# A change to a kernel

A Trainium2 kernel in raw Bass. Each change is traced through the code before it is run; then its result is given, and at the end why.

## The inputs

From the reference program:

~~~python
kernel_name = 'mk_vit_tower_postln_d1_tok_img768_r4_80e2cc'
~~~

The reference program's inputs, by name, type and shape:

~~~text
x: float32 [32, 3, 96, 96]
L0_tok_W: float32 [192, 768]
L0_tok_b: float32 [192]
L0_attn_qv_w: float32 [192, 384]
L0_attn_k_w: float32 [192, 192]
L0_attn_proj_w: float32 [192, 192]
L0_attn_proj_b: float32 [192]
L0_attn_ln_g: float32 [192]
L0_attn_ln_b: float32 [192]
L0_attn_fc1_w: float32 [192, 48]
L0_attn_fc1_b: float32 [48]
L0_attn_fc2_w: float32 [48, 24]
L0_attn_fc2_b: float32 [24]
L0_ffn_ln1_g: float32 [192]
L0_ffn_ln1_b: float32 [192]
L0_ffn_qkv_w: float32 [192, 576]
L0_ffn_qkv_b: float32 [576]
L0_ffn_proj_w: float32 [192, 192]
L0_ffn_proj_b: float32 [192]
L0_ffn_ln2_g: float32 [192]
L0_ffn_ln2_b: float32 [192]
L0_ffn_gate_w: float32 [192, 8]
L0_ffn_w1: float32 [8, 192, 768]
L0_ffn_b1: float32 [8, 768]
L0_ffn_w2: float32 [8, 768, 192]
L0_ffn_b2: float32 [8, 192]
~~~

## The kernel

This version passes the check below. Parts that the changes do not touch are left out, as marked.

~~~python
from contextlib import ExitStack
import concourse.bass as bass
from concourse import mybir
ALU = mybir.AluOpType
ACT = mybir.ActivationFunctionType
F32 = mybir.dt.float32
F16 = mybir.dt.float16
I32, U32 = mybir.dt.int32, mybir.dt.uint32
BF16 = mybir.dt.bfloat16
AX_X = mybir.AxisListType.X
B, N, C = 32, 36, 192
NREF = 10
BM = B - NREF
HEADS, HD = 12, 16
JB = 3
T = JB * N
NT = -(-B // JB)
NTOK = NT * T
MT = -(-BM // JB)
KF = 6
HF = C // 2
E1, E2 = C // 4, C // 8
STEPS = 3
EXP, HID = 8, 768
HJ = HID // 128
EPS = 1e-5
SCALE = float(HD) ** -0.5
COS_EPS = 1e-8
FIRST_REF = BM * N - (MT - 1) * T
LAST = B * N - (NT - 1) * T
CHUNKS = [(0, 4), (4, 4), (8, 3)]
P = 128
W = C + 2
CAP = -(-B * N // P) * P
NTILE = 2 * B * N // P + EXP - 1
RING, YB = 6, 3
ZEROS = [(z, min(NT, EXP * CAP // 96 - z)) for z in range(0, EXP * CAP // 96, NT)]
PASSES = ((0, 0), (0, 1), (1, 0))
PIECES = 3 + 3 * EXP
BAR = 2.0 ** 15
V_TOKB, V_APB, V_ALG, V_ALB, V_FPB = range(5)
G_DIFF, G_LN1, G_LN2 = range(3)
def vit_kernel(nc, d, out):
    with ExitStack() as ctx:
        def sb(name, shape, dt=F32):
            return ctx.enter_context(nc.sbuf_tensor(name, shape, dt))
        def sem(name):
            return ctx.enter_context(nc.semaphore(name))
        bank = [ctx.enter_context(nc.psum_tensor(f"bank{i}", [128, 512], F32)) for i in range(8)]
# ... lines 50 to 70 left out
        b1 = sb("b1", [128, EXP, HJ])
        ident = sb("ident", [P, P])
        sel = sb("sel", [T, 2, T])
        colm = sb("colm", [HF, JB, T])
        rowm = sb("rowm", [T, 4])
        bdm = sb("bdm", [HF, 2, HF])
        route = sb("route", [P, 64])
        rank = sb("rank", [T, 2, P])
        h_all = sb("h", [P, NT, C])
        h = h_all[0:T]
        hT_all = sb("hT", [P, 2, NTOK])
        hT = hT_all[0:HF]
        e1T = sb("e1T", [E1, NTOK])
# ... lines 84 to 95 left out
        spare = xT[:].rearrange("p t k n -> p (t k n)")
# ... lines 97 to 107 left out
        stats = sb("stats", [P, 2, 6])
        mv = sb("mv", [P, 4, 2])
        veps = sb("veps", [P, 1])
        nhalf = sb("nhalf", [P, 1])
# ... lines 112 to 116 left out
        x1 = sb("x1", [T, 2, C])
        def at(place, n, rows, dt=F32):
            v = spare[0:rows, place:place + (n if dt == F32 else n // 2)]
            return v if dt == F32 else v.bitcast(dt)
# ... lines 121 to 137 left out
        base = h
        row = sb("row", [T, NT, W + 1])
        eid = route[:, 0:2 * EXP].rearrange("p (a e) -> p a e", a=2)
        eoff = route[:, 16:24]
        tok2 = route[0:T, 24:24 + NT]
        beyond = route[0:T, 35:36]
        place_p = route[:, 36:37]
        turns = route[:, 38:38 + NTILE]
        best = sb("best", [T, NT, EXP])
        best_at = sb("best_at", [T, EXP], U32)
        mm8 = sb("mm8", [T, 2, 2, EXP])
        chosen = sb("chosen", [T, 2, EXP])
        taken = sb("taken", [P, EXP])
        pos = sb("pos", [T, EXP])
        pick = sb("pick", [T, 2, EXP])
        to = sb("to", [T, 2])
        dst = sb("dst", [T, NT, 2], U32)
        vv = sb("vv", [T, 4, NT])
# ... lines 156 to 158 left out
        ones8 = sb("ones8", [P, EXP])
        wk = sb("wk", [P, 2, EXP])
        reached = sb("reached", [P, NTILE, EXP + 1])
        own = sb("own", [P, NTILE, EXP])
        prod = sb("prod", [P, NTILE, EXP])
        of = sb("of", [P, 3, NTILE])
        exp_i = sb("exp_i", [1, NTILE], I32)
        row_i = sb("row_i", [1, NTILE], I32)
        valid = sb("valid", [P, NTILE], U32)
        goes = sb("goes", [P, 2], U32)
        ydst = sb("ydst", [P, NTILE], U32)
        xsrt = spare[:, 0:NTILE * W].rearrange("p (i w) -> p i w", i=NTILE)
        hidf = spare[:, NTILE * W:NTILE * W + 2 * HID].rearrange("p (b n) -> p b n", b=2)
        x32 = spare[0:HF, NTILE * W + 2 * HID:NTILE * W + 2 * HID + 4 * P].rearrange("p (b k n) -> p b k n", b=2, k=2)
        xh, xl = sb("xh", [HF, 2, 2, P], F16), sb("xl", [HF, 2, 2, P], BF16)
        parts = xs_all[:].rearrange("p t c -> p (t c)")
        hidh = parts[:, 0:HID].bitcast(F16).rearrange("p (b j n) -> p b j n", b=2, j=HJ)
        hidl = parts[:, HID:2 * HID].bitcast(BF16).rearrange("p (b j n) -> p b j n", b=2, j=HJ)
        ysb = qkbm[:].rearrange("p a g t -> p (a g t)")[:, 0:YB * C].rearrange("p (b c) -> p b c", b=YB)
        b2 = hT_all[:].rearrange("p k n -> p (k n)")[:, 0:EXP * C].rearrange("p (e c) -> p e c", e=EXP)
        yab = spare[0:T, 0:NT * 2 * C].rearrange("p (t k c) -> p t k c", t=NT, k=2)
        srt_dram = nc.dram_tensor("srt_dram", [EXP * CAP, W], F32, kind="Internal").ap()
        y_dram = nc.dram_tensor("y_dram", [2 * NTOK, C], F32, kind="Internal").ap()
        SCR = MT
        scratch = nc.dram_tensor("scratch", [SCR, JB * HEADS * N * HD], F32, kind="Internal").ap()
# ... lines 184 to 189 left out
        srt_in = [sem(f"srt_in{b}") for b in range(RING)]
        y_stored = [sem(f"y_stored{b}") for b in range(YB)]
        yab_in = [sem(f"yab_in{t}") for t in range(NT)]
        o_stored = [sem(f"o_stored{i}") for i in range(2)]
        oc_loaded = [sem(f"oc_loaded{i}") for i in range(4)]
        S = {}
        for name in ("tok_psum h_ready hT_psum hT_ready e1_psum e1_ready ex_psum sq_ready nrm_ready "
                     "exn_ready rb_psum cos_ready th_ready k_psum k_ready g_psum g_ready wqg_psum wqg_ready "
                     "xs_ready hm_ready scaled xT_psum xT_ready qT_psum qv_psum qp_ready vm_ready qTm_ready r_psum rm_ready o_psum "
                     "o_ready ocT_psum ocT_ready y_psum y_read var_ready std_ready pool_chain "
                     "fb_psum fb_ready ones_ready x1_ready h1_ready x1T_psum x1T_ready x1h_ready qk_psum qk_ready v_psum v_ready vl_ready qkh_ready qkl_ready x1l_ready aol_ready vbh_ready "
                     "s_psum nmax_ready p_exp pT_psum pTh_ready pTl_ready ao_psum ao_ready aoT_psum aoT_ready pr_psum "
                     "res_ready hb_ready base_ready xn_ready xnT_psum xnT_ready "
                     "lg_psum gex_in gex_ready chosen_ready rank_psum taken_ready dst_ready zeros_ready zeroed row_stored exp_ready place_ready "
                     "b2_in srtT_psum srtT_ready xh_ready xl_ready hid_psum hid_ready hidh_ready hidl_ready y_tile_psum y_ready ydst_ready "
                     "high_ready low_ready out_ready out_stored dve_chain").split():
            S[name] = sem(name)
        block = ctx.enter_context(nc.Block())
        NI = STEPS * MT
        def turn_of(q):
            return 3 + q // 2 if q < 6 else q
        def hid_turn(i, j):
            return i * (HJ // 2) + j // 2
        def hid_block(i, j):
            return bank[2 + hid_turn(i, j) % 4][:, (j % 2) * P:(j % 2 + 1) * P]
        def weights(q, low):
            if q < 2:
                return wqk[low][:, q].rearrange("p k c -> p (k c)"), stage[q % 4][0:HF, 0:4 * C]
            if q == 2:
                return wvp[low][:].rearrange("p a k c -> p (a k c)"), stage[q % 4][0:HF, 0:4 * C]
            e, k = (q - 3) // 3, q % 3
            if k < 2:
                return (w1h, w1l)[low][:, e, k, :], stage[q % 4][0:HF, 0:HID]
            return (w2h, w2l)[low][:, e].rearrange("p j c -> p (j c)"), stage[q % 4]
        EARLY = ["vecs", "fc1", "fc1b", "fc2", "fc2b", "ident", "sel", "rowm", "kw", "wqT", "bdm"]
        DIFF = ["wq", "wqv", "colm", "wpa", "gains"]
        FFN = ["vbb", "qkbm", "gate", "b1", "route", "rank"]
# ... lines 227 to 230 left out
        def _(sp):
# ... lines 232 to 243 left out
            for i in range(NI + 1):
# ... lines 245 to 256 left out
                for q in range(PIECES):
# ... lines 258 to 262 left out
                    if q >= 4:
                        sp.wait_ge(S["low_ready"], q - 3)
                    e, k = q // 3 - 1, q % 3
                    if e < 0:
                        sp.dma_start(stage[q % 4][0:HF, 0:4 * C], d["wqkvp"][q]).then_inc(piece_in[q % 4], 16)
                    elif k < 2:
                        sp.dma_start(stage[q % 4][0:HF, 0:HID], d["w1"][e, :, k]).then_inc(piece_in[q % 4], 16)
                    else:
                        sp.dma_start(stage[q % 4], d["w2"][e]).then_inc(piece_in[q % 4], 16)
            sp.wait_ge(S["lg_psum"], NT)
            sp.dma_start(b2, d["b2"]).then_inc(S["b2_in"], 16)
            sp.wait_ge(S["place_ready"], 1)
            sp.wait_ge(S["row_stored"], 16 * 2 * NT)
            for i in range(NTILE):
                place = sp.value_load(row_i[0:1, i:i + 1], min_val=0, max_val=EXP * CAP - P)
                if i >= RING:
                    sp.wait_ge(S["srtT_psum"], i - RING + 1)
                sp.dma_start(xsrt[:, i], srt_dram[bass.ds(place, P)]).then_inc(srt_in[i % RING], 16)
            for b in range(YB):
                sp.wait_ge(y_stored[b], 16 * len(range(b, NTILE, YB)))
            for t in range(NT):
                n = T if t < NT - 1 else LAST
                sp.dma_start(yab[0:n, t].rearrange("p k c -> p (k c)"),
                             y_dram[2 * t * T:2 * (t * T + n)].rearrange("(p k) c -> p (k c)", k=2)).then_inc(yab_in[t], 16)
            out_tiles = out.rearrange("b n c -> (b n) c")
            for t in range(NT):
                n = T if t < NT - 1 else LAST
                sp.wait_ge(S["out_ready"], t + 1)
                sp.dma_start(out_tiles[t * T:t * T + n], yab[0:n, t, 0]).then_inc(S["out_stored"], 16)
            sp.wait_ge(S["out_stored"], 16 * NT)
        @block.tensor
        def _(pe):
            def mm(o, l, r, start=True, stop=True):
                return nc.tensor.matmul(o, l, r, start=start, stop=stop)
            def turn(o, i):
                for f in range(2):
                    last = nc.tensor.transpose(o[:, f, :], i[:, f * HF:(f + 1) * HF], ident[0:T, 0:T])
                return last
            def halves(b):
                return bank[b][0:HF, 0:2 * T].rearrange("p (f t) -> p f t", f=2)
            halves2 = bank[0][0:HF, 2 * T:4 * T].rearrange("p (f t) -> p f t", f=2)
            def split_mm(o, left, right):
                n = len(left) * len(PASSES)
                for m, (k, (a, b)) in enumerate((k, ab) for k in range(len(left)) for ab in PASSES):
                    last = mm(o, left[k][a], right[k][b], m == 0, m == n - 1)
                return last
# ... lines 309 to 404 left out
            def to_columns(t):
                pe.wait_ge(S["x1_ready"], t + 1)
                turn(halves(0), x1[:, t % 2]).then_inc(S["x1T_psum"], 1)
# ... lines 408 to 415 left out
            def logits(t):
                pe.wait_ge(S["xnT_ready"], t + 1)
                for k in range(2):
                    last = mm(bank[7][0:T, 400:400 + EXP], xnT[:, k, t * T:(t + 1) * T], gate[:, k, :], k == 0, k == 1)
                last.then_inc(S["lg_psum"], 1)
            def ranks(t):
                mm(bank[7][0:T, 416:416 + EXP], rank[:, 0, 0:T], chosen[:, t % 2])
                mm(bank[7][:, 432:432 + EXP], rank[:, 1, :], chosen[:, t % 2]).then_inc(S["rank_psum"], 1)
            for i in range(NT + 6):
# ... lines 425 to 496 left out
                if 0 <= i - 3 < NT:
# ... lines 498 to 500 left out
                    split_mm(bank[0][0:T, 0:C], [(aoTh[:, k], aoTl[:, k]) for k in range(2)],
                             [(wvp[0][:, 1, k], wvp[1][:, 1, k]) for k in range(2)]).then_inc(S["pr_psum"], 1)
            def srtT(b):
                return bank[b][0:HF, 0:2 * P].rearrange("p (k n) -> p k n", k=2)
            def columns_of(i):
                pe.wait_ge(srt_in[i % RING], 16 * (i // RING + 1))
                if i >= 2:
                    pe.wait_ge(S["srtT_ready"], i - 1)
                for f in range(2):
                    last = nc.tensor.transpose(srtT(i % 2)[:, f, :], xsrt[:, i, f * HF:(f + 1) * HF], ident[:])
                last.then_inc(S["srtT_psum"], 1)
            def first(i, e):
                pe.wait_ge(S["xh_ready"], i + 1)
                pe.wait_ge(S["xl_ready"], i + 1)
                for j in range(HJ):
                    if j % 2 == 0 and hid_turn(i, j) >= 4:
                        pe.wait_ge(S["hid_ready"], 2 * (hid_turn(i, j) - 3))
                    o = hid_block(i, j)
                    for k in range(2):
                        high, low = (w[:, bass.ds(e, 1), k, j * P:(j + 1) * P].rearrange("p a n -> p (a n)") for w in (w1h, w1l))
                        mm(o, high, xh[:, i % 2, k], k == 0, False)
                        mm(o, high, xl[:, i % 2, k], False, False)
                        last = mm(o, low, xh[:, i % 2, k], False, k == 1)
                    if j % 2 == 1:
                        last.then_inc(S["hid_psum"], 1)
            def second(i, e):
                if i >= 2:
                    pe.wait_ge(S["y_ready"], i - 1)
                for j in range(HJ):
                    if j % 3 == 0:
                        pe.wait_ge(S["hidh_ready"], 2 * i + j // 3 + 1)
                        pe.wait_ge(S["hidl_ready"], 2 * i + j // 3 + 1)
                    high, low = (w[:, bass.ds(e, 1), j, :].rearrange("p a n -> p (a n)") for w in (w2h, w2l))
                    o = bank[6 + i % 2][:, 0:C]
                    mm(o, hidh[:, i % 2, j], high, j == 0, False)
                    mm(o, hidl[:, i % 2, j], high, False, False)
                    last = mm(o, hidh[:, i % 2, j], low, False, j == HJ - 1)
                last.then_inc(S["y_tile_psum"], 1)
            columns_of(0)
            pe.wait_ge(S["exp_ready"], 1)
            e = [None, None]
            for i in range(NTILE + 1):
                if i + 1 < NTILE:
                    columns_of(i + 1)
                if i < NTILE:
                    e[i % 2] = pe.value_load(exp_i[0:1, i:i + 1], min_val=0, max_val=EXP - 1)
                    first(i, e[i % 2])
                if i >= 1:
                    second(i - 1, e[(i - 1) % 2])
        @block.scalar
        def _(act):
            def copy(o, i):
                return nc.scalar.activation(o, i, ACT.Copy)
            def halves(b):
                return bank[b][0:HF, 0:2 * T].rearrange("p (f t) -> p f t", f=2)
            halves2 = bank[0][0:HF, 2 * T:4 * T].rearrange("p (f t) -> p f t", f=2)
# ... lines 557 to 559 left out
            for c, (t0, n) in enumerate(CHUNKS):
                act.wait_ge(S["e1_psum"], c + 1)
                nc.scalar.activation(e1T[:, t0 * T:(t0 + n) * T], bank[4 + c][0:E1, 0:n * T], ACT.Gelu, bias=fc1b[:, 0:1]).then_inc(S["e1_ready"], 1)
            act.wait_ge(S["zeros_ready"], 1)
            blank = row[0:96].rearrange("p t w -> p (t w)")
# ... lines 565 to 567 left out
            for i in range(4):
                act.wait_ge(S["k_psum"], i + 1)
                src = bank[i][0:T, 0:C]
                if i == 0:
                    nc.scalar.activation(kref[:, i, :], src, ACT.Copy, scale=rowm[:, 3:4]).then_inc(S["k_ready"], 1)
                else:
                    copy(kref[:, i, :], src).then_inc(S["k_ready"], 1)
            act.wait_ge(S["sq_ready"], 1)
            nc.scalar.activation(nrm[:], nrm[:], ACT.Sqrt).then_inc(S["nrm_ready"], 1)
            act.wait_ge(S["cos_ready"], 1)
            nc.scalar.activation(th[:], cosm[:], ACT.Tanh, scale=12.5).then_inc(S["th_ready"], 1)
            def affine(o, i, which):
                for f in range(2):
                    last = nc.scalar.activation(o[:, f], i[:, f], ACT.Identity, scale=gains[:, which, 0, f:f + 1], bias=gains[:, which, 1, f:f + 1])
                return last
            for i in range(NI + 5):
# ... lines 584 to 592 left out
                if i < NT:
                    if i < MT:
                        act.wait_ge(S["xs_ready"], i + 1)
                    nc.scalar.activation(h[:, i], h[:, i], ACT.Copy, scale=mask2[:, i:i + 1] if i < MT else 2.0).then_inc(S["hm_ready"], 1)
                for q in (q for q in range(PIECES) if turn_of(q) == i):
                    act.wait_ge(piece_in[q % 4], 16 * (q // 4 + 1))
                    if q == 0:
                        act.wait_ge(S["scaled"], 1)
                    copy(*weights(q, 0)).then_inc(S["high_ready"], 1)
                if 5 <= i < NI + 5:
                    q = i - 5
# ... lines 604 to 618 left out
                if 1 <= i <= NI:
# ... lines 620 to 623 left out
                    copy(osb[:, q % 4], bank[5][0:T, 0:C]).then_inc(S["o_ready"], 1)
            act.wait_ge(S["low_ready"], PIECES)
            def columns(t):
                act.wait_ge(S["x1T_psum"], t + 1)
                if t >= 1:
                    act.wait_ge(S["x1l_ready"], t)
                affine(x1T, halves(0), G_LN1).then_inc(S["x1T_ready"], 1)
                act.wait_ge(S["x1T_ready"], t + 1)
                if t >= 2:
                    act.wait_ge(S["v_psum"], t - 1)
                copy(x1Th[:, t % 2], x1T).then_inc(S["x1h_ready"], 1)
# ... lines 635 to 679 left out
            act.wait_ge(S["gex_in"], 1)
            nc.scalar.activation(vv[:, 1, :], vv[:, 0, :], ACT.Exp).then_inc(S["gex_ready"], 1)
            def srtT_affine(i):
                act.wait_ge(S["srtT_psum"], i + 1)
                if i >= 2:
                    act.wait_ge(S["xl_ready"], i - 1)
                affine(x32[:, i % 2], bank[i % 2][0:HF, 0:2 * P].rearrange("p (k n) -> p k n", k=2), G_LN2).then_inc(S["srtT_ready"], 1)
            srtT_affine(0)
            act.wait_ge(S["exp_ready"], 1)
            for i in range(NTILE):
                if i + 1 < NTILE:
                    srtT_affine(i + 1)
                e = act.value_load(exp_i[0:1, i:i + 1], min_val=0, max_val=EXP - 1)
                for j in range(HJ):
                    act.wait_ge(S["hid_psum"], hid_turn(i, j) + 1)
                    if i >= 2 and j == 0:
                        act.wait_ge(S["hidl_ready"], 2 * (i - 1))
                    nc.scalar.activation(hidf[:, i % 2, j * P:(j + 1) * P], hid_block(i, j), ACT.Gelu,
                                         bias=b1[:, bass.ds(e, 1), j]).then_inc(S["hid_ready"], 1)
        @block.vector
        def _(dve):
            V = nc.vector
            halves2 = bank[0][0:HF, 2 * T:4 * T].rearrange("p (f t) -> p f t", f=2)
            chain = [0]
            n_ln = [0]
            def link(ins):
                chain[0] += 1
                ins.then_inc(S["dve_chain"], 1)
                dve.wait_ge(S["dve_chain"], chain[0])
            def vec(v):
                return vecs[:, v, :]
            def moments(x):
                b = n_ln[0] % 2
                if n_ln[0] >= 2:
                    dve.wait_ge(S["var_ready"], n_ln[0] - 1)
                link(V.bn_stats(stats[0:x.shape[0], b], x))
                n_ln[0] += 1
                V.bn_aggr(mv[0:x.shape[0], (n_ln[0] - 1) % 4], stats[0:x.shape[0], b]).then_inc(S["var_ready"], 1)
                return n_ln[0] - 1
            def centred(o, x, n, r=rstd):
                rows = x.shape[0]
                return V.tensor_scalar(o, x, mv[0:rows, n % 4, 0:1], r[0:rows, n % 4:n % 4 + 1], ALU.subtract, ALU.mult)
            link(V.memset(ones8[:], 1.0))
            link(V.memset(ends[:, 0:1], 0.0))
            link(V.memset(ydst[:], 1 << 20))
            dve.wait_ge(early_in, 16 * len(EARLY))
            for t in range(NT):
                dve.wait_ge(S["tok_psum"], t + 1)
                V.tensor_tensor(h[:, t], bank[t % 2][0:T, 0:C], vec(V_TOKB), ALU.add).then_inc(S["h_ready"], 1)
# ... lines 729 to 731 left out
            link(V.tensor_tensor(exs[:], ex[:], ex[:], ALU.mult))
            V.tensor_reduce(nrm[:], exs[:], AX_X, ALU.add).then_inc(S["sq_ready"], 1)
            dve.wait_ge(S["g_psum"], 1)
            V.tensor_tensor(gbd[:], bank[2][0:HF, 0:C].rearrange("p (f c) -> p f c", f=2),
                            bdm[:, 1:2, :].broadcast_to([HF, 2, HF]), ALU.mult).then_inc(S["g_ready"], 1)
            dve.wait_ge(S["wqg_psum"], 1)
            dve.wait_ge(attn_in, 16 * len(DIFF))
# ... lines 739 to 741 left out
            link(V.reciprocal(nrm[:], nrm[:]))
            V.tensor_tensor(ex[:], ex[:], nrm[:, :, None].broadcast_to([T, NT, E2]), ALU.mult).then_inc(S["exn_ready"], 1)
            dve.wait_ge(S["rb_psum"], 1)
            dve.wait_ge(S["exn_ready"], 1)
            link(V.tensor_copy(rb[:], bank[6][0:T, 0:E2]))
            link(V.tensor_tensor(exs[:, 0:MT], ex[:, 0:MT], rb[:, None, :].broadcast_to([T, MT, E2]), ALU.mult))
            V.tensor_reduce(cosm[:], exs[:, 0:MT], AX_X, ALU.add).then_inc(S["cos_ready"], 1)
            dve.wait_ge(S["th_ready"], 1)
            link(V.tensor_scalar(mask[:], th[:], 0.5, 0.5, ALU.mult, ALU.add))
            link(V.tensor_tensor(mask[:, MT - 1:MT], mask[:, MT - 1:MT], rowm[:, 0:1], ALU.mult))
            link(V.tensor_scalar(mask2[:], mask[:], -1.0, 2.0, ALU.mult, ALU.add))
            for t in range(MT):
                V.tensor_scalar(xs[:, t], h[:, t], mask[:, t:t + 1], None, ALU.mult).then_inc(S["xs_ready"], 1)
            first = {}
            def combine(t):
                dve.wait_ge(S["hm_ready"], t + 1)
                if t < MT:
                    link(V.scalar_tensor_tensor(out=xs[:, t], in0=xs[:, t], scalar=mask[:, t:t + 1], in1=h[:, t], op0=ALU.mult, op1=ALU.add))
                first[t] = moments((xs if t < MT else h)[:, t])
            def normalise(t):
                dve.wait_ge(S["std_ready"], first[t] + 1)
                if t >= 2:
                    dve.wait_ge(S["x1T_psum"], t - 1)
                src = (xs if t < MT else h)[:, t]
                centred(x1[:, t % 2], src, first[t], rstd1).then_inc(S["x1_ready"], 1)
                centred(h1[:, t], src, first[t]).then_inc(S["h1_ready"], 1)
            turned = {}
            for i in range(NI + 6):
# ... lines 770 to 815 left out
            def columns_low(t):
                dve.wait_ge(S["x1h_ready"], t + 1)
                V.tensor_tensor(x1Tl[:, t % 2], x1T, x1Th[:, t % 2], ALU.subtract).then_inc(S["x1l_ready"], 1)
# ... lines 819 to 839 left out
            def send_to(t):
                dve.wait_ge(S["rank_psum"], t + 1)
                link(V.tensor_tensor(pos[:], bank[7][0:T, 416:416 + EXP], taken[0:T], ALU.add))
                V.tensor_tensor(taken[:], taken[:], bank[7][:, 432:432 + EXP], ALU.add).then_inc(S["taken_ready"], 1)
                link(V.tensor_tensor(pick[:], mm8[:, t % 2], pos[:, None, :].broadcast_to([T, 2, EXP]), ALU.mult))
                link(V.tensor_reduce(to[:], pick[:], AX_X, ALU.add))
                if t == NT - 1:
                    link(V.tensor_scalar(to[:], to[:], beyond, None, ALU.add))
                V.tensor_copy(dst[:, t], to[:]).then_inc(S["dst_ready"], 1)
            values = bank[7][0:T, HEADS * (HD + 1):HEADS * (HD + 1) + C]
            for i in range(NT + 6):
# ... lines 851 to 880 left out
                if second is not None:
                    dve.wait_ge(S["std_ready"], second + 1)
                    centred(row[:, t, 0:C], yb[:, t % 2], second).then_inc(S["xn_ready"], 1)
                if 1 <= i <= NT:
                    t = i - 1
# ... lines 886 to 890 left out
                if 0 <= i - 2 < NT:
# ... lines 892 to 898 left out
                    V.tensor_tensor(ao[:, t % 2].rearrange("p (u d) -> p u d", u=HEADS), heads[:, :, 0:HD],
                                    prec[:, :, None].broadcast_to([T, HEADS, HD]), ALU.mult).then_inc(S["ao_ready"], 1)
                if 0 <= i - 3 < NT:
                    t = i - 3
# ... lines 903 to 921 left out
                                 ends[:, None, :].broadcast_to([P, NTILE, EXP + 1]), ALU.is_ge))
            link(V.tensor_tensor(own[:], reached[:, :, 0:EXP], reached[:, :, 1:EXP + 1], ALU.subtract))
            def looked_up(k, v):
                link(V.tensor_tensor(prod[:], own[:], v[:, None, :].broadcast_to([P, NTILE, EXP]), ALU.mult))
                link(V.tensor_reduce(of[:, k], prod[:], AX_X, ALU.add))
            looked_up(0, eid[:, 0])
            V.tensor_copy(exp_i[:], of[0:1, 0]).then_inc(S["exp_ready"], 1)
            link(V.scalar_tensor_tensor(out=wk[:, 1], in0=ends[:, 0:EXP], scalar=-float(P), in1=eoff, op0=ALU.mult, op1=ALU.add))
            looked_up(1, wk[:, 1])
            V.scalar_tensor_tensor(out=row_i[:], in0=turns[0:1], scalar=float(P), in1=of[0:1, 1], op0=ALU.mult, op1=ALU.add).then_inc(S["place_ready"], 1)
            link(V.tensor_tensor(count[:], taken[:], eoff, ALU.subtract))
            link(V.scalar_tensor_tensor(out=count[:], in0=ends[:, 0:EXP], scalar=float(P), in1=count[:], op0=ALU.mult, op1=ALU.add))
            looked_up(2, count[:])
            link(V.scalar_tensor_tensor(out=of[:, 2], in0=turns, scalar=-float(P), in1=of[:, 2], op0=ALU.mult, op1=ALU.add))
            link(V.tensor_scalar(valid[:], of[:, 2], place_p, None, ALU.is_gt))
            V.tensor_tensor(vv[:, 0, :], best[:, :, 1], best[:, :, 0], ALU.subtract).then_inc(S["gex_in"], 1)
            dve.wait_ge(S["gex_ready"], 1)
            link(V.tensor_scalar(vv[:, 2, :], vv[:, 1, :], 1.0, None, ALU.add))
            link(V.reciprocal(vv[:, 2, :], vv[:, 2, :]))
            link(V.tensor_tensor(vv[:, 3, :], vv[:, 1, :], vv[:, 2, :], ALU.mult))
            def sorted_high(i):
                dve.wait_ge(S["srtT_ready"], i + 1)
                V.tensor_copy(xh[:, i % 2], x32[:, i % 2]).then_inc(S["xh_ready"], 1)
            def split(i):
                for a in range(2):
                    cols = slice(a * 3 * P, (a + 1) * 3 * P)
                    o = slice(a * 3, (a + 1) * 3)
                    dve.wait_ge(S["hid_ready"], HJ * i + 3 * (a + 1))
                    if i >= 2 and a == 0:
                        dve.wait_ge(S["y_tile_psum"], i - 1)
                    high = hidh[:, i % 2, o].rearrange("p j n -> p (j n)")
                    V.tensor_copy(high, hidf[:, i % 2, cols]).then_inc(S["hidh_ready"], 1)
                    dve.wait_ge(S["hidh_ready"], 2 * i + a + 1)
                    V.tensor_tensor(hidl[:, i % 2, o].rearrange("p j n -> p (j n)"), hidf[:, i % 2, cols], high, ALU.subtract).then_inc(S["hidl_ready"], 1)
            def goes_to(i):
                link(V.scalar_tensor_tensor(out=goes[:, 0:1], in0=xsrt[:, i, C + 1:C + 2], scalar=of[:, 0, i:i + 1], in1=xsrt[:, i, C:C + 1],
                                            op0=ALU.not_equal, op1=ALU.add))
                V.copy_predicated(ydst[:, i:i + 1], valid[:, i:i + 1], goes[:, 0:1]).then_inc(S["ydst_ready"], 1)
            dve.wait_ge(S["b2_in"], 16)
            sorted_high(0)
            for i in range(NTILE + 1):
                if i + 1 < NTILE:
                    sorted_high(i + 1)
                if i < NTILE:
                    dve.wait_ge(srt_in[i % RING], 16 * (i // RING + 1))
                    goes_to(i)
                    split(i)
                if i >= 1:
                    q = i - 1
                    e = dve.value_load(exp_i[0:1, q:q + 1], min_val=0, max_val=EXP - 1)
                    dve.wait_ge(S["y_tile_psum"], q + 1)
                    if q >= YB:
                        dve.wait_ge(y_stored[q % YB], 16 * (q // YB))
                    V.tensor_tensor(ysb[:, q % YB], bank[6 + q % 2][:, 0:C], b2[:, bass.ds(e, 1)].rearrange("p a c -> p (a c)"), ALU.add).then_inc(S["y_ready"], 1)
            last_n = {}
            for t in range(NT + 1):
                if t < NT:
                    n = T if t < NT - 1 else LAST
                    acc = base[0:n, t]
                    dve.wait_ge(yab_in[t], 16)
                    for k in range(2):
                        link(V.scalar_tensor_tensor(out=acc, in0=yab[0:n, t, k], scalar=vv[0:n, 2 + k, t:t + 1], in1=acc, op0=ALU.mult, op1=ALU.add))
                    last_n[t] = moments(acc)
                if t >= 1:
                    m = T if t < NT else LAST
                    k = last_n[t - 1]
                    dve.wait_ge(S["std_ready"], k + 1)
                    centred(yab[0:m, t - 1, 0], base[0:m, t - 1], k).then_inc(S["out_ready"], 1)
        @block.gpsimd
        def _(pool):
            G = nc.gpsimd
            chain, n_ln = [0], [0]
            def link(ins):
                chain[0] += 1
                ins.then_inc(S["pool_chain"], 1)
                pool.wait_ge(S["pool_chain"], chain[0])
            def root(twice=False, rows=T):
                n = n_ln[0]
                k = slice(n % 4, n % 4 + 1)
                n_ln[0] += 1
                var = mv[0:rows, n % 4, 1:2]
                pool.wait_ge(S["var_ready"], n + 1)
                ve = veps[0:rows]
                link(G.tensor_scalar(ve, var, EPS, None, ALU.add))
                last = G.tensor_tensor(rstd[0:rows, k], ve, nhalf[0:rows], ALU.pow)
                if twice:
                    link(last)
                    link(G.tensor_tensor(ve, var, rstd[0:rows, k], ALU.mult))
                    link(G.tensor_tensor(ve, ve, rstd[0:rows, k], ALU.mult))
                    link(G.tensor_scalar(ve, ve, EPS, None, ALU.add))
                    link(G.tensor_tensor(ve, ve, nhalf[0:rows], ALU.pow))
                    last = G.tensor_tensor(rstd1[:, k], ve, rstd[0:rows, k], ALU.mult)
                last.then_inc(S["std_ready"], 1)
                pool.wait_ge(S["std_ready"], n + 1)
            G.memset(row[:], 0.0).then_inc(S["zeros_ready"], 1)
            link(G.memset(nhalf[:], -0.5))
            for i in range(3, NI + 6):
# ... lines 1019 to 1022 left out
                for q in (q for q in range(PIECES) if turn_of(q) == i):
                    o, w = weights(q, 1)
                    pool.wait_ge(S["high_ready"], q + 1)
                    G.tensor_tensor(o, w, weights(q, 0)[0], ALU.subtract).then_inc(S["low_ready"], 1)
            def send(t):
                pool.wait_ge(S["dst_ready"], t + 1)
                for k in range(2):
                    G.indirect_dma_start(srt_dram, bass.IndirectOffsetOnAxis(dst[:, t, k:k + 1], 0), row[:, t, 0:W], None,
                                         bounds_check=EXP * CAP - 1, oob_is_err=False).then_inc(S["row_stored"], 16)
            for i in range(NT + 6):
                if 0 <= i - 4 < NT:
                    root()
                if i < NT:
                    for a in range(2):
                        pool.wait_ge(S["qkh_ready"], 2 * i + a + 1)
                        if i >= 1 and a == 0:
                            pool.wait_ge(S["s_psum"], i)
                        G.tensor_tensor(qkl[:, a], qkT[:, a], qkh[:, a], ALU.subtract).then_inc(S["qkl_ready"], 1)
                if i + 3 < NT:
                    root(twice=True)
                if 0 <= i - 4 < NT:
                    t = i - 4
                    pool.wait_ge(S["res_ready"], t + 1)
                    G.tensor_tensor(base[:, t], yb[:, t % 2], h1[:, t], ALU.add).then_inc(S["base_ready"], 1)
                if 0 <= i - 3 < NT:
                    t = i - 3
                    pool.wait_ge(S["h1_ready"], t + 1)
                    pool.wait_ge(S["fb_ready"], 1)
                    if t >= 2:
                        pool.wait_ge(S["res_ready"], t - 1)
                    G.tensor_tensor(hb[:, t % 2], h1[:, t], fbias[:], ALU.add).then_inc(S["hb_ready"], 1)
                if 0 <= i - 6 < NT:
                    send(i - 6)
            def sorted_low(i):
                pool.wait_ge(S["xh_ready"], i + 1)
                if i >= 2:
                    pool.wait_ge(S["hid_psum"], HJ // 2 * (i - 1))
                G.tensor_tensor(xl[:, i % 2], x32[:, i % 2], xh[:, i % 2], ALU.subtract).then_inc(S["xl_ready"], 1)
            sorted_low(0)
            for i in range(NTILE + 1):
                if i + 1 < NTILE:
                    sorted_low(i + 1)
                if i >= 1:
                    q = i - 1
                    pool.wait_ge(S["y_ready"], q + 1)
                    pool.wait_ge(S["ydst_ready"], q + 1)
                    G.indirect_dma_start(y_dram, bass.IndirectOffsetOnAxis(ydst[:, q:q + 1], 0), ysb[:, q % YB], None,
                                         bounds_check=2 * NTOK - 1, oob_is_err=False).then_inc(y_stored[q % YB], 16)
            for t in range(NT):
                root(rows=T if t < NT - 1 else LAST)
def kernel(**inputs):
    import numpy as np
    import concourse.bacc as bacc
    from concourse.bass_utils import run_bass_kernel_spmd
    a = {k.replace("L0_", ""): np.asarray(v) for k, v in inputs.items()}
    def halves(w):
        return w.reshape(2, HF, -1).transpose(1, 0, 2)
# ... lines 1080 to 1082 left out
    place = np.arange(T) % N
# ... lines 1084 to 1092 left out
    for j in range(JB):
        for u in range(5):
            qkbm[0, :, :, HD + 3 * u + j] = np.where(image != j, np.float32(BAR), np.float32(0))
            qkbm[1, :, :, HD + 3 * u + j] = np.where(image == j, np.float32(-BAR), np.float32(0))
    vec = [a["tok_b"], a["attn_proj_b"], a["attn_ln_g"], a["attn_ln_b"], a["ffn_proj_b"]]
    gains = [[a[ln + "_g"], a[ln + "_b"]] for ln in ("attn_ln", "ffn_ln1", "ffn_ln2")]
    route = np.zeros((P, 64), np.float32)
    route[:, 0:16] = np.tile(np.arange(EXP), 2)
    route[:, 16:24] = np.arange(EXP) * CAP
    route[:T, 24:24 + NT] = 2 * (np.arange(NT)[None] * T + np.arange(T)[:, None])
    route[LAST:, 35] = 1 << 20
    route[:, 36] = np.arange(P)
    route[:, 38:38 + NTILE] = np.arange(NTILE)
    data = {
        "xT": x.reshape(NT, T, KF, 128).transpose(0, 3, 2, 1),
        "tokw": a["tok_W"].reshape(C, KF, 128).transpose(2, 1, 0),
        "vecs": np.broadcast_to(np.stack(vec)[None], (T, 5, C)),
        "gains": np.stack([np.stack(g) for g in gains]).reshape(3, 2, 2, HF).transpose(3, 0, 1, 2),
        "vbb": np.broadcast_to(halves(qkv_b[2 * C:, None]), (HF, 2, T)),
        "fc1": halves(a["attn_fc1_w"]), "fc1b": a["attn_fc1_b"][:, None], "fc2": a["attn_fc2_w"],
# ... lines 1113 to 1131 left out
    for name, v in data.items():
        v = np.ascontiguousarray(v, dtype=np.float32)
        arrays["in_" + name] = v
        aps[name] = nc.dram_tensor("in_" + name, v.shape, F32, kind="ExternalInput").ap()
    out = nc.dram_tensor("out", (B, N, C), F32, kind="ExternalOutput").ap()
# ... lines 1137 to 1140 left out
~~~

## The check

Each version is built for the chip and then run in the instruction-level simulator with its race detector on. The run must end, and the outputs must be finite and agree with the reference within bounds. A version can fail by a data race, a semaphore race, a deadlock, NaN or inf, wrong values, a read of memory that it has not written, or a refusal by the build. The simulator fills memory that was never written with NaN and refuses most reads of bytes that still belong to an earlier tile.

## Change 1, to the kernel above

~~~diff
--- before.py
+++ after.py
@@ -33,10 +33,13 @@
 W = C + 2
 CAP = -(-B * N // P) * P
 NTILE = 2 * B * N // P + EXP - 1
-RING, YB = 6, 3
+RING, YB = 8, 3
+PACK = 7
+GROUPS = ((0, 2), (2, 5), (5, 8), (8, 11))
 ZEROS = [(z, min(NT, EXP * CAP // 96 - z)) for z in range(0, EXP * CAP // 96, NT)]
 PASSES = ((0, 0), (0, 1), (1, 0))
 PIECES = 3 + 3 * EXP
+NPACK = -(-NTILE // PACK)
 BAR = 2.0 ** 15
 V_TOKB, V_APB, V_ALG, V_ALB, V_FPB = range(5)
 G_DIFF, G_LN1, G_LN2 = range(3)
@@ -74,7 +77,7 @@
         colm = sb("colm", [HF, JB, T])
         rowm = sb("rowm", [T, 4])
         bdm = sb("bdm", [HF, 2, HF])
-        route = sb("route", [P, 64])
+        route = sb("route", [P, 104])
         rank = sb("rank", [T, 2, P])
         h_all = sb("h", [P, NT, C])
         h = h_all[0:T]
@@ -143,6 +146,7 @@
         beyond = route[0:T, 35:36]
         place_p = route[:, 36:37]
         turns = route[:, 38:38 + NTILE]
+        powers = route[0:1, 96:96 + PACK]
         best = sb("best", [T, NT, EXP])
         best_at = sb("best_at", [T, EXP], U32)
         mm8 = sb("mm8", [T, 2, 2, EXP])
@@ -162,14 +166,19 @@
         own = sb("own", [P, NTILE, EXP])
         prod = sb("prod", [P, NTILE, EXP])
         of = sb("of", [P, 3, NTILE])
-        exp_i = sb("exp_i", [1, NTILE], I32)
+        exp_f = sb("exp_f", [1, 2, NPACK, PACK])
+        pack_f = sb("pack_f", [1, NPACK])
+        packs = sb("packs", [1, NPACK], I32)
         row_i = sb("row_i", [1, NTILE], I32)
         valid = sb("valid", [P, NTILE], U32)
         goes = sb("goes", [P, 2], U32)
         ydst = sb("ydst", [P, NTILE], U32)
-        xsrt = spare[:, 0:NTILE * W].rearrange("p (i w) -> p i w", i=NTILE)
-        hidf = spare[:, NTILE * W:NTILE * W + 2 * HID].rearrange("p (b n) -> p b n", b=2)
-        x32 = spare[0:HF, NTILE * W + 2 * HID:NTILE * W + 2 * HID + 4 * P].rearrange("p (b k n) -> p b k n", b=2, k=2)
+        xsrt = spare[:, 0:RING * W].rearrange("p (i w) -> p i w", i=RING)
+        hidf = spare[:, RING * W:RING * W + 2 * HID].rearrange("p (b n) -> p b n", b=2)
+        x32 = spare[0:HF, RING * W + 2 * HID:RING * W + 2 * HID + 4 * P].rearrange("p (b k n) -> p b k n", b=2, k=2)
+        dg = spare[0:T, 4752:4752 + NT * 2 * T].rearrange("p (t k n) -> p t k n", t=NT, k=2)
+        mva = sb("mva", [T, NT, 2])
+        rsa = sb("rsa", [T, 3, NT])
         xh, xl = sb("xh", [HF, 2, 2, P], F16), sb("xl", [HF, 2, 2, P], BF16)
         parts = xs_all[:].rearrange("p t c -> p (t c)")
         hidh = parts[:, 0:HID].bitcast(F16).rearrange("p (b j n) -> p b j n", b=2, j=HJ)
@@ -202,7 +211,7 @@
                      "res_ready hb_ready base_ready xn_ready xnT_psum xnT_ready "
                      "lg_psum gex_in gex_ready chosen_ready rank_psum taken_ready dst_ready zeros_ready zeroed row_stored exp_ready place_ready "
                      "b2_in srtT_psum srtT_ready xh_ready xl_ready hid_psum hid_ready hidh_ready hidl_ready y_tile_psum y_ready ydst_ready "
-                     "high_ready low_ready out_ready out_stored dve_chain").split():
+                     "gates_ready dg_ready acc_psum mva_ready rsa_ready high_ready low_ready out_ready out_stored dve_chain").split():
             S[name] = sem(name)
         block = ctx.enter_context(nc.Block())
         NI = STEPS * MT
@@ -212,6 +221,10 @@
             return i * (HJ // 2) + j // 2
         def hid_block(i, j):
             return bank[2 + hid_turn(i, j) % 4][:, (j % 2) * P:(j % 2 + 1) * P]
+        def expert_of(engine, loaded, i):
+            if i % PACK == 0:
+                loaded[0] = engine.value_load(packs[0:1, i // PACK:i // PACK + 1], min_val=0, max_val=EXP ** PACK - 1)
+            return (loaded[0] >> 3 * (i % PACK)) & EXP - 1
         def weights(q, low):
             if q < 2:
                 return wqk[low][:, q].rearrange("p k c -> p (k c)"), stage[q % 4][0:HF, 0:4 * C]
@@ -277,7 +290,8 @@
                 place = sp.value_load(row_i[0:1, i:i + 1], min_val=0, max_val=EXP * CAP - P)
                 if i >= RING:
                     sp.wait_ge(S["srtT_psum"], i - RING + 1)
-                sp.dma_start(xsrt[:, i], srt_dram[bass.ds(place, P)]).then_inc(srt_in[i % RING], 16)
+                    sp.wait_ge(S["ydst_ready"], i - RING + 1)
+                sp.dma_start(xsrt[:, i % RING], srt_dram[bass.ds(place, P)]).then_inc(srt_in[i % RING], 16)
             for b in range(YB):
                 sp.wait_ge(y_stored[b], 16 * len(range(b, NTILE, YB)))
             for t in range(NT):
@@ -507,7 +521,7 @@
                 if i >= 2:
                     pe.wait_ge(S["srtT_ready"], i - 1)
                 for f in range(2):
-                    last = nc.tensor.transpose(srtT(i % 2)[:, f, :], xsrt[:, i, f * HF:(f + 1) * HF], ident[:])
+                    last = nc.tensor.transpose(srtT(i % 2)[:, f, :], xsrt[:, i % RING, f * HF:(f + 1) * HF], ident[:])
                 last.then_inc(S["srtT_psum"], 1)
             def first(i, e):
                 pe.wait_ge(S["xh_ready"], i + 1)
@@ -538,15 +552,35 @@
                 last.then_inc(S["y_tile_psum"], 1)
             columns_of(0)
             pe.wait_ge(S["exp_ready"], 1)
-            e = [None, None]
+            e, loaded = [None, None], [None]
             for i in range(NTILE + 1):
                 if i + 1 < NTILE:
                     columns_of(i + 1)
                 if i < NTILE:
-                    e[i % 2] = pe.value_load(exp_i[0:1, i:i + 1], min_val=0, max_val=EXP - 1)
+                    e[i % 2] = expert_of(pe, loaded, i)
                     first(i, e[i % 2])
                 if i >= 1:
                     second(i - 1, e[(i - 1) % 2])
+            def start_sum(t):
+                n = T if t < NT - 1 else LAST
+                mm(bank[t % 8][0:n, 0:C], ident[0:n, 0:n], base[0:n, t], True, False)
+            pe.wait_ge(S["base_ready"], NT)
+            pe.wait_ge(S["srtT_ready"], NTILE)
+            pe.wait_ge(S["hid_ready"], HJ * NTILE)
+            for t in range(8):
+                if t == 6:
+                    pe.wait_ge(S["y_ready"], NTILE)
+                start_sum(t)
+            pe.wait_ge(S["dg_ready"], 2 * NT)
+            for t in range(NT):
+                n = T if t < NT - 1 else LAST
+                pe.wait_ge(yab_in[t], 16)
+                if t >= 8:
+                    pe.wait_ge(S["out_ready"], t - 7)
+                    start_sum(t)
+                for k in range(2):
+                    last = mm(bank[t % 8][0:n, 0:C], dg[0:n, t, k, 0:n], yab[0:n, t, k], False, k == 1)
+                last.then_inc(S["acc_psum"], 1)
         @block.scalar
         def _(act):
             def copy(o, i):
@@ -686,16 +720,24 @@
                 affine(x32[:, i % 2], bank[i % 2][0:HF, 0:2 * P].rearrange("p (k n) -> p k n", k=2), G_LN2).then_inc(S["srtT_ready"], 1)
             srtT_affine(0)
             act.wait_ge(S["exp_ready"], 1)
+            loaded = [None]
             for i in range(NTILE):
                 if i + 1 < NTILE:
                     srtT_affine(i + 1)
-                e = act.value_load(exp_i[0:1, i:i + 1], min_val=0, max_val=EXP - 1)
+                e = expert_of(act, loaded, i)
                 for j in range(HJ):
                     act.wait_ge(S["hid_psum"], hid_turn(i, j) + 1)
                     if i >= 2 and j == 0:
                         act.wait_ge(S["hidl_ready"], 2 * (i - 1))
                     nc.scalar.activation(hidf[:, i % 2, j * P:(j + 1) * P], hid_block(i, j), ACT.Gelu,
                                          bias=b1[:, bass.ds(e, 1), j]).then_inc(S["hid_ready"], 1)
+            act.wait_ge(S["acc_psum"], 1)
+            for g, (first, end) in enumerate(GROUPS):
+                act.wait_ge(S["rsa_ready"], g + 1)
+                for t in range(first, end):
+                    n = T if t < NT - 1 else LAST
+                    nc.scalar.activation(yab[0:n, t, 0], bank[t % 8][0:n, 0:C], ACT.Identity, scale=rsa[0:n, 1, t:t + 1],
+                                         bias=rsa[0:n, 2, t:t + 1]).then_inc(S["out_ready"], 1)
         @block.vector
         def _(dve):
             V = nc.vector
@@ -719,6 +761,7 @@
             def centred(o, x, n, r=rstd):
                 rows = x.shape[0]
                 return V.tensor_scalar(o, x, mv[0:rows, n % 4, 0:1], r[0:rows, n % 4:n % 4 + 1], ALU.subtract, ALU.mult)
+            link(V.memset(exp_f[:], 0.0))
             link(V.memset(ones8[:], 1.0))
             link(V.memset(ends[:, 0:1], 0.0))
             link(V.memset(ydst[:], 1 << 20))
@@ -925,7 +968,10 @@
                 link(V.tensor_tensor(prod[:], own[:], v[:, None, :].broadcast_to([P, NTILE, EXP]), ALU.mult))
                 link(V.tensor_reduce(of[:, k], prod[:], AX_X, ALU.add))
             looked_up(0, eid[:, 0])
-            V.tensor_copy(exp_i[:], of[0:1, 0]).then_inc(S["exp_ready"], 1)
+            link(V.tensor_copy(exp_f[:, 0].rearrange("p g q -> p (g q)")[:, 0:NTILE], of[0:1, 0]))
+            link(V.tensor_tensor(exp_f[:, 1], exp_f[:, 0], powers[:, None, :].broadcast_to([1, NPACK, PACK]), ALU.mult))
+            link(V.tensor_reduce(pack_f[:], exp_f[:, 1], AX_X, ALU.add))
+            V.tensor_copy(packs[:], pack_f[:]).then_inc(S["exp_ready"], 1)
             link(V.scalar_tensor_tensor(out=wk[:, 1], in0=ends[:, 0:EXP], scalar=-float(P), in1=eoff, op0=ALU.mult, op1=ALU.add))
             looked_up(1, wk[:, 1])
             V.scalar_tensor_tensor(out=row_i[:], in0=turns[0:1], scalar=float(P), in1=of[0:1, 1], op0=ALU.mult, op1=ALU.add).then_inc(S["place_ready"], 1)
@@ -938,7 +984,7 @@
             dve.wait_ge(S["gex_ready"], 1)
             link(V.tensor_scalar(vv[:, 2, :], vv[:, 1, :], 1.0, None, ALU.add))
             link(V.reciprocal(vv[:, 2, :], vv[:, 2, :]))
-            link(V.tensor_tensor(vv[:, 3, :], vv[:, 1, :], vv[:, 2, :], ALU.mult))
+            V.tensor_tensor(vv[:, 3, :], vv[:, 1, :], vv[:, 2, :], ALU.mult).then_inc(S["gates_ready"], 1)
             def sorted_high(i):
                 dve.wait_ge(S["srtT_ready"], i + 1)
                 V.tensor_copy(xh[:, i % 2], x32[:, i % 2]).then_inc(S["xh_ready"], 1)
@@ -954,10 +1000,11 @@
                     dve.wait_ge(S["hidh_ready"], 2 * i + a + 1)
                     V.tensor_tensor(hidl[:, i % 2, o].rearrange("p j n -> p (j n)"), hidf[:, i % 2, cols], high, ALU.subtract).then_inc(S["hidl_ready"], 1)
             def goes_to(i):
-                link(V.scalar_tensor_tensor(out=goes[:, 0:1], in0=xsrt[:, i, C + 1:C + 2], scalar=of[:, 0, i:i + 1], in1=xsrt[:, i, C:C + 1],
+                link(V.scalar_tensor_tensor(out=goes[:, 0:1], in0=xsrt[:, i % RING, C + 1:C + 2], scalar=of[:, 0, i:i + 1], in1=xsrt[:, i % RING, C:C + 1],
                                             op0=ALU.not_equal, op1=ALU.add))
                 V.copy_predicated(ydst[:, i:i + 1], valid[:, i:i + 1], goes[:, 0:1]).then_inc(S["ydst_ready"], 1)
             dve.wait_ge(S["b2_in"], 16)
+            loaded = [None]
             sorted_high(0)
             for i in range(NTILE + 1):
                 if i + 1 < NTILE:
@@ -968,25 +1015,16 @@
                     split(i)
                 if i >= 1:
                     q = i - 1
-                    e = dve.value_load(exp_i[0:1, q:q + 1], min_val=0, max_val=EXP - 1)
+                    e = expert_of(dve, loaded, q)
                     dve.wait_ge(S["y_tile_psum"], q + 1)
                     if q >= YB:
                         dve.wait_ge(y_stored[q % YB], 16 * (q // YB))
                     V.tensor_tensor(ysb[:, q % YB], bank[6 + q % 2][:, 0:C], b2[:, bass.ds(e, 1)].rearrange("p a c -> p (a c)"), ALU.add).then_inc(S["y_ready"], 1)
-            last_n = {}
-            for t in range(NT + 1):
-                if t < NT:
-                    n = T if t < NT - 1 else LAST
-                    acc = base[0:n, t]
-                    dve.wait_ge(yab_in[t], 16)
-                    for k in range(2):
-                        link(V.scalar_tensor_tensor(out=acc, in0=yab[0:n, t, k], scalar=vv[0:n, 2 + k, t:t + 1], in1=acc, op0=ALU.mult, op1=ALU.add))
-                    last_n[t] = moments(acc)
-                if t >= 1:
-                    m = T if t < NT else LAST
-                    k = last_n[t - 1]
-                    dve.wait_ge(S["std_ready"], k + 1)
-                    centred(yab[0:m, t - 1, 0], base[0:m, t - 1], k).then_inc(S["out_ready"], 1)
+            for t in range(NT):
+                n = T if t < NT - 1 else LAST
+                dve.wait_ge(S["acc_psum"], t + 1)
+                link(V.bn_stats(stats[0:n, t % 2], bank[t % 8][0:n, 0:C]))
+                V.bn_aggr(mva[0:n, t], stats[0:n, t % 2]).then_inc(S["mva_ready"], 1)
         @block.gpsimd
         def _(pool):
             G = nc.gpsimd
@@ -1059,17 +1097,25 @@
                     pool.wait_ge(S["hid_psum"], HJ // 2 * (i - 1))
                 G.tensor_tensor(xl[:, i % 2], x32[:, i % 2], xh[:, i % 2], ALU.subtract).then_inc(S["xl_ready"], 1)
             sorted_low(0)
+            pool.wait_ge(S["gates_ready"], 1)
             for i in range(NTILE + 1):
                 if i + 1 < NTILE:
                     sorted_low(i + 1)
+                if i < 2 * NT:
+                    G.tensor_scalar(dg[:, i // 2, i % 2], ident[0:T, 0:T], vv[:, 2 + i % 2, i // 2:i // 2 + 1], None, ALU.mult).then_inc(S["dg_ready"], 1)
                 if i >= 1:
                     q = i - 1
                     pool.wait_ge(S["y_ready"], q + 1)
                     pool.wait_ge(S["ydst_ready"], q + 1)
                     G.indirect_dma_start(y_dram, bass.IndirectOffsetOnAxis(ydst[:, q:q + 1], 0), ysb[:, q % YB], None,
                                          bounds_check=2 * NTOK - 1, oob_is_err=False).then_inc(y_stored[q % YB], 16)
-            for t in range(NT):
-                root(rows=T if t < NT - 1 else LAST)
+            for first, end in GROUPS:
+                pool.wait_ge(S["mva_ready"], end)
+                rs = rsa[:, :, first:end]
+                link(G.tensor_scalar(rs[:, 0], mva[:, first:end, 1], EPS, None, ALU.add))
+                link(G.tensor_tensor(rs[:, 1], rs[:, 0], nhalf[0:T].broadcast_to([T, end - first]), ALU.pow))
+                link(G.tensor_tensor(rs[:, 0], mva[:, first:end, 0], rs[:, 1], ALU.mult))
+                G.tensor_scalar(rs[:, 2], rs[:, 0], -1.0, None, ALU.mult).then_inc(S["rsa_ready"], 1)
 def kernel(**inputs):
     import numpy as np
     import concourse.bacc as bacc
@@ -1096,13 +1142,14 @@
             qkbm[1, :, :, HD + 3 * u + j] = np.where(image == j, np.float32(-BAR), np.float32(0))
     vec = [a["tok_b"], a["attn_proj_b"], a["attn_ln_g"], a["attn_ln_b"], a["ffn_proj_b"]]
     gains = [[a[ln + "_g"], a[ln + "_b"]] for ln in ("attn_ln", "ffn_ln1", "ffn_ln2")]
-    route = np.zeros((P, 64), np.float32)
+    route = np.zeros((P, 104), np.float32)
     route[:, 0:16] = np.tile(np.arange(EXP), 2)
     route[:, 16:24] = np.arange(EXP) * CAP
     route[:T, 24:24 + NT] = 2 * (np.arange(NT)[None] * T + np.arange(T)[:, None])
     route[LAST:, 35] = 1 << 20
     route[:, 36] = np.arange(P)
     route[:, 38:38 + NTILE] = np.arange(NTILE)
+    route[:, 96:96 + PACK] = float(EXP) ** np.arange(PACK)
     data = {
         "xT": x.reshape(NT, T, KF, 128).transpose(0, 3, 2, 1),
         "tokw": a["tok_W"].reshape(C, KF, 128).transpose(2, 1, 0),
~~~

### Trace

1. Hunks in order.
- Constants: `RING` 6→8, `PACK = 7`, `GROUPS`, `NPACK`.
- `route` grows to 104 columns, with `powers = route[0:1, 96:103]`.
- `exp_i` is replaced by `exp_f`, `pack_f` and `packs`.
- `xsrt` becomes a ring of 8; `hidf` and `x32` move down in `spare`. `dg`, `mva` and `rsa` are new.
- New semaphores: gates_ready, dg_ready, acc_psum, mva_ready, rsa_ready.
- `expert_of` unpacks the expert number on each engine.
- SP: an extra `ydst_ready` wait and a ring index.
- PE: ring index, unpacking, and a final sum in all eight banks.
- ACT: unpacking, and final normalisation from PSUM into `yab`.
- DVE: memset of `exp_f`, packing, `gates_ready`, ring index, and the final loop becomes bn_stats/bn_aggr into `mva`.
- Pool: builds `dg`; `root(rows=...)` is replaced by four grouped computations over `mva`.
- Host: the `route` data.

2. Sizes. NT = 11, T = 108, LAST = 1152-1080 = 72, NTILE = 18+7 = 25, NPACK = 4, W = 194. `spare` holds 11·6·108 = 7128 floats if `xT` carries NT·KF·T per partition (its declaration is left out). `xsrt` takes 0:1552, `hidf` 1552:3088, `x32` 3088:3600, `dg` 4752:4752+2376 = 7128. `yab` takes 0:4224. So `dg` is disjoint from all of them and ends exactly at the end.

3. Packing. Does the unused tail hold NaN? 4·7 = 28 slots and 25 are copied; slots 25..27 come from `V.memset(exp_f[:], 0.0)`. The largest sum is 8^7-1 = 2097151, below 2^24, so fp32 is exact. `powers` at columns 96..102 do not meet `turns` at 38..62. Each step is linked, and the last increments `exp_ready`. Python reads the return as `(x >> (3*(i%7))) & 7`; for i = 24, `packs[3]` is shifted by 9, which is slot 3 of group 3, correct. PE at i = 7 still uses the expression of tile 6 from the older load. Two loaded values were live together in the old code also, and each `value_load` returns its own value. The DVE loads `packs` only after many later linked instructions.

4. Input ring. At i = 8, SP waits `srtT_psum >= 1` and `ydst_ready >= 1`, which are tile 0's two readers (the PE transpose and `goes_to(0)`). At i = 24 it waits for 17, tile 16, the same slot 0. The count `16 * (i // RING + 1)` for i = 24 is 64, the fourth DMA on srt_in0. `goes_to(i)` stands behind `sorted_high(i + 1)` on DVE, so it needs its own tile and the next one but none later, and the ring holds 8, so there is no cycle.

5. Reuse by `yab`. SP waits for every y store. These follow `y_ready` 25 and `ydst_ready` 25, hence after the last reads of `xsrt`, `hidf` and `x32`. That closes the overlap of 0:3600.

6. `dg`. Pool waits `gates_ready` (incremented by the write of `vv[:, 3]`; `vv[:, 2]` is linked before it). DVE increments it before `sorted_high(0)`, but Pool waits for it after `sorted_low(0)`; both come in time. Trips i = 0..21 of 26 make 22 increments, and PE waits `2 * NT` = 22. The operands are SBUF only, as GpSimd needs. Earlier users of `spare` above 4752 through `at` are left out.

7. PE banks. Tiles 0..5 start after `srtT_ready` 25 and `hid_ready` 150, the last reads of banks 0..5. Tile 6 waits `y_ready` 25, covering banks 6 and 7. `start_sum` sets start, clearing the bank's bits; the two following products have start False and accumulate on the same n rows. For t = 10, n = 72 everywhere: `ident[0:72, 0:72]`, `base[0:72, 10]`, `dg[0:72, ...]`, `yab[0:72, 10]`. Tile 8 in bank 0 waits `out_ready >= 1`, tile 10 waits 3. No deadlock: group (5,8) needs only `mva_ready` 8, and group (8,11) needs tiles 8..10, which need outputs 0..2, released by groups 0 and 1.

8. Could DVE and ACT meet in a bank? ACT reads tile t only after `rsa_ready` for its group, which follows `mva_ready >= end`, hence after DVE's reads of those banks. Tile 8's bank 0 is rewritten after ACT's tile 0. ACT's write of `yab[:, t, 0]` follows `acc_psum` t+1 through the same chain. Ordered.

9. `stats` reuse: `bn_stats` of t+2 comes after the wait on t+1's linked `bn_stats`, and the Vector queue is strict FIFO, so t's `bn_aggr` is behind it.

10. Who writes every byte of `mva` before Pool reads it? The only writer is `V.bn_aggr(mva[0:n, t], ...)`. For t = 0..9, n = 108. For t = 10, n = 72, so `mva[72:108, 10, :]` has no writer. `mva` is a new `sb("mva", [T, NT, 2])`, and no memset of it appears in any added line; the omitted unchanged lines cannot name it.

11. Pool's first three groups: (0,2), (2,5), (5,8) read only full columns. The fourth waits `mva_ready >= 11` and issues `G.tensor_scalar(rs[:, 0], mva[:, first:end, 1], EPS, None, ALU.add)` with first = 8, end = 11. The partition range is all 108 and column 10 is included. Partitions 72..107 of column 10 are read, 36 never-written values. The later `pow` and both multiplies carry them on, and `mva[:, first:end, 0]` reads another 36.

12. Does a row limit elsewhere rescue this? The removed code used `root(rows=T if t < NT - 1 else LAST)`, reading 72 rows for the last tile. The new group has no row argument. ACT later reads only `rsa[0:n, ...]` with n = 72, so the output would stay finite; but the read itself happens, and memory never written is filled with NaN. The order of semaphores cannot affect it.

13. Weighing. Packing, ring, PSUM reuse and the semaphore chain hold on the printed lines. The certain fault is the fourth Pool group reading `mva[72:108, 10]` unwritten, on every schedule. NaN on the way is the same event seen by its value; the cause is the unwritten read. The forecast is a failure as a read of memory never written, with a residue that the check tolerates it because those rows reach no output.

Verdict before the run: it reads memory that it has not written, or goes out of bounds (chance of passing: 22 in 100).

### Result

The version read memory that it had not written, or went out of bounds.

~~~text
RuntimeError: Attempt to read data for sbuf tensor mva (id: 95) accessed memory that's partially uninitialized
~~~

## Trying a fix

Steps 10 and 11 found it: the message's `mva` is the tensor whose `mva[72:108, 10, :]` no `bn_aggr` writes, while the group (8, 11) reads it on 108 partitions. Defined bytes are needed before those reads; one linked memset supplies them and keeps Pool's grouped computation.

~~~diff
--- before.py
+++ after.py
@@ -763,4 +763,5 @@
                 return V.tensor_scalar(o, x, mv[0:rows, n % 4, 0:1], r[0:rows, n % 4:n % 4 + 1], ALU.subtract, ALU.mult)
             link(V.memset(exp_f[:], 0.0))
+            link(V.memset(mva[:], 0.0))
             link(V.memset(ones8[:], 1.0))
             link(V.memset(ends[:, 0:1], 0.0))
~~~

The memset completes before any `bn_aggr` and, through `mva_ready`, before Pool reads. The 36 padding rows then hold mean and variance 0, so `pow` sees 1e-5 and stays finite; ACT never reads those rows of `rsa` for tile 10. `link` raises its own count, and no space is added. The remaining risk is a hidden race, in reuse of `stats` or in left-out users of `spare` under `dg`. The first fault lay near the end, which favours a pass. Chance of passing: 86 in 100.

The patched version passed the check.

The first run stopped at the read of `mva`; the pass shows that no other read is refused once `mva` is defined. The patched version was not run on a chip. The memset adds one linked Vector instruction before the loops and keeps the change whole. It quiets the check: every output is computed as before, and the fourth group still covers rows 72..107. Another place is that group: its last tile could be split off and limited to `LAST` rows, which no run tested.

## Why change 1 failed

The rule comes from the message and the stated check: a GpSimd `tensor_scalar`'s read of never-written memory is refused, whether or not its result is used. Before the change, `root(rows=T if t < NT - 1 else LAST)` limited the last tile's read to the rows its `moments` call had written.

By the code, only the checker objects: the arithmetic stays within each partition, and ACT reads `rsa[0:n, ...]` with n = 72. That is not run on a chip.

The trace in hindsight. Steps 10 and 11 decided it: they set the writer's rows against the grouped reader's rows. Step 12 rightly named the removed row limit and showed that the unwritten rows reach no output.

The patched version passes the check, which supports in the simulator the packing, the ring of 8, the bank reuse and the `out_ready` waits. Step 2 rested on the left-out declaration of `xT`, and step 6 left open the earlier users of `spare`; the run showed no fault from either, in the simulator only.

To carry over. When per-tile work is batched into one instruction over several tiles, compare the rows written for the short last tile with the rows the batched read covers, especially where a per-tile row limit was removed.
